# A change to a kernel

A Trainium2 kernel in raw Bass. Each change is traced through the code before it is run; then its result is given, and at the end why.

## The inputs

From the reference program:

~~~python
kernel_name = 'mk_xattn_ffn_d4_seqx_r4_a3c9ac'
~~~

The reference program's inputs, by name, type and shape:

~~~text
x: float32 [1, 2048, 256]
ctx_768: float32 [1, 1601, 192]
mask_BxS2_bf1: bool [1, 1601]
L0_xattn_Wq: float32 [256, 256]
L0_xattn_bq: float32 [256]
L0_xattn_Wkv: float32 [512, 192]
L0_xattn_bkv: float32 [512]
L0_xattn_Wo: float32 [256, 256]
L0_xattn_bo: float32 [256]
L0_ffn_gate_weight: float32 [16, 256]
L0_ffn_expert_up: float32 [16, 256, 128]
L0_ffn_expert_down: float32 [16, 128, 256]
L0_ffn_shared_up: float32 [256, 512]
L0_ffn_shared_down: float32 [512, 256]
L1_xattn_wq: float32 [256, 256]
L1_xattn_bq: float32 [256]
L1_xattn_wk: float32 [192, 256]
L1_xattn_bk: float32 [256]
L1_xattn_wv: float32 [192, 256]
L1_xattn_bv: float32 [256]
L1_xattn_wo: float32 [256, 256]
L1_xattn_bo: float32 [256]
L1_ffn_router_w: float32 [8, 256]
L1_ffn_w1: float32 [8, 1024, 256]
L1_ffn_b1: float32 [8, 1024]
L1_ffn_w2: float32 [8, 256, 1024]
L1_ffn_b2: float32 [8, 256]
L2_xattn_Wq: float32 [256, 256]
L2_xattn_bq: float32 [256]
L2_xattn_Wk: float32 [256, 192]
L2_xattn_bk: float32 [256]
L2_xattn_Wv: float32 [256, 192]
L2_xattn_bv: float32 [256]
L2_xattn_Wo: float32 [256, 256]
L2_xattn_bo: float32 [256]
L2_ffn_Wg: float32 [256, 8]
L2_ffn_bg: float32 [8]
L2_ffn_We: float32 [8, 256, 256]
L2_ffn_be: float32 [8, 256]
L3_xattn_Wq: float32 [256, 256]
L3_xattn_Wk: float32 [192, 256]
L3_xattn_Wv: float32 [192, 256]
L3_xattn_Wo: float32 [256, 256]
L3_ffn_router_w: float32 [256, 16]
L3_ffn_router_b: float32 [16]
L3_ffn_w_gate: float32 [16, 256, 352]
L3_ffn_w_up: float32 [16, 256, 352]
L3_ffn_w_down: float32 [16, 352, 256]
L3_ffn_sw_gate: float32 [256, 352]
L3_ffn_sw_up: float32 [256, 352]
L3_ffn_sw_down: float32 [352, 256]
~~~

## The kernel

This version passes the check below. Parts that the changes do not touch are left out, as marked.

~~~python
import concourse.bass as bass
from concourse import mybir
from contextlib import ExitStack
T, D, S, DC = 2048, 256, 1601, 192
P = 128
NT = T // P
Q = 512
NQ = T // Q
TPQ = Q // P
NK = (S + P - 1) // P
KREM = S - (NK - 1) * P
NG = 4
# ... lines 13 to 16 left out
CT = (CAP + P - 1) // P
CLAST = CAP - (CT - 1) * P
TILES = 2 * NT + 7
BEYOND = 8192.0
NF = 1024
EARLY = 3
RING = 8
# ... lines 24 to 32 left out
    def __init__(self, sem, n=0):
        self.sem, self.n, self.it, self.per, self.first = sem, n, None, 0, 0
# ... lines 35 to 41 left out
    def at(self, back=0):
        v = self.n - back
        assert v > 0, self.sem
        return v if self.it is None or self.per == 0 else (self.it - self.first) * self.per + v
# ... lines 46 to 48 left out
def side_schedule(g, hpg, first, last, queries=False):
# ... lines 50 to 73 left out
    at = {0: dict(aggr=20, root=21, norm=22, turn=24, query=26, split=28, first=33, per=2),
          2: dict(aggr=16, root=17, norm=18, turn=20, query=22, split=25, first=30, per=3)}[L]
# ... lines 76 to 85 left out
def projection_order(L, part):
    keys, values = [("key", u) for u in range(8)], [("value", v) for v in range(NK)]
# ... lines 88 to 92 left out
class Staging:
    def __init__(self, counts, landed):
        self.counts, self.landed = counts, landed
        self.last, self.n = [None, None], 0
    def take(self, kind):
        buf, before = self.n % 2, self.last[self.n % 2]
        self.n += 1
        self.counts[kind].step()
        self.landed[kind][buf].step(16)
        self.last[buf] = (self.counts[kind].sem, self.counts[kind].n,
                          self.landed[kind][buf].sem, self.landed[kind][buf].n)
        return buf, before
def build(nc, A, out):
# ... lines 106 to 116 left out
    with ctx:
        def sb(name, shape, dt=f32, stack=ctx):
            return stack.enter_context(nc.sbuf_tensor(name, shape, dt))
        def sem(name):
            return ctx.enter_context(nc.semaphore(name))
# ... lines 122 to 156 left out
        with att:
# ... lines 158 to 160 left out
            DEN = [sb(f"row_sum{i}", [32, 64], f32, att) for i in range(2)]
# ... lines 162 to 194 left out
        with tab:
# ... lines 196 to 211 left out
            TF = sb("tile_expert", [P, TILES], f32, rows_tab)
            TE = sb("tile_expert_i", [P, TILES], i32, rows_tab)
            TM = sb("tile_match", [P, TILES], f32, rows_tab)
            TB = sb("tile_match_bias", [P, TILES, 8], f32, rows_tab)
            BT = sb("tile_bias", [P, TILES, 8], f32, rows_tab)
            EH = sb("tile_expert_hot", [8, TILES], f32, rows_tab)
# ... lines 218 to 225 left out
            with routing:
                sb("skip_early", [P, EARLY, 4 * NF], f32, routing)
# ... lines 228 to 233 left out
                POS = sb("place", [P, NT, 16], f32, routing)
                B1 = sb("b1", [8, NF], f32, routing)
# ... lines 236 to 246 left out
            with all_l1:
                WA = sb("w_all", [P, 8, 2 * NF + NF // P * D], f32, all_l1)
            rows_tab.close()
        HA = xnT[:, 0, 0:NF]
        HB = xnT[:, 0, NF:2 * NF]
# ... lines 252 to 254 left out
        YT = [xnT[:, i // 4, i % 4 * 2 * D:(i % 4 + 1) * 2 * D].rearrange("p (r d) -> p r d", r=2) for i in range(RING)]
        PS = ctx.enter_context(nc.psum_tensor("ps", [P, 8, 512], f32))
# ... lines 257 to 272 left out
        s_v = sem("s_v")
# ... lines 274 to 310 left out
        s_gl = sem("s_gl")
# ... lines 312 to 318 left out
        s_ctc = sem("s_ctc")
        s_by = sem("s_by")
        s_w = [sem(f"s_w{i}") for i in range(2)]
        s_wx = [sem(f"s_wx{i}") for i in range(4)]
        s_h = sem("s_h")
        s_sg = sem("s_sg")
        s_hr = sem("s_hr")
        s_y = sem("s_y")
        s_yf = sem("s_yf")
        s_po = sem("s_po")
        s_oh = sem("s_oh")
# ... lines 330 to 335 stand in the diff
        s_tr = sem("s_tr")
        s_te = sem("s_te")
        s_yc = sem("s_yc")
        s_yd = [sem(f"s_yd{i}") for i in range(2)]
        s_yg = [sem(f"s_yg{i}") for i in range(RING)]
        s_we = [sem(f"s_we{e}") for e in range(8)]
        s_wr = sem("s_wr")
        s_ti = sem("s_ti")
        s_up = sem("s_up")
        s_uc = sem("s_uc")
        s_ut = sem("s_ut")
        s_ge = sem("s_ge")
        s_out = sem("s_out")
        HR_FREE, YF_FREE, Y_FREE = 4, 4, 2 * TPQ
# ... lines 350 to 361 left out
        ix0 = {1: 1, 3: 1 + 2 * NT + 1}
# ... lines 363 to 372 left out
        def _(sp):
# ... lines 374 to 377 left out
            staged = Staging({"key": Count(s_kp), "query": Count(s_qp)},
                             {"key": [Count(s) for s in s_kd], "query": [Count(s) for s in s_qd]})
# ... lines 380 to 413 left out
            def store_key_parts(u):
                buf, _ = staged.take("key")
# ... lines 416 to 422 left out
            def store_query_parts(c, m):
                buf, _ = staged.take("query")
# ... lines 425 to 496 left out
            for L in range(4):
                E = FFN[L]["E"]
                sp.dma_start(GW[:, L], A[f"gw{L}"].rearrange("(k p) e -> p k e", p=P),
                             allow_slow_non_contiguous=True).then_inc(s_gl, 16)
                if L >= 2:
                    sp.dma_start(GB[:, L, 0:E], A[f"gb{L}"].partition_broadcast(P)).then_inc(s_gl, 16)
# ... lines 503 to 517 left out
            for L in range(4):
# ... lines 519 to 570 left out
                if L == 2:
                    sp.dma_start(B2[:], A["b2_2"]).then_inc(s_gl, 16)
                def load_whole_expert(e):
                    sp.dma_start(WA[:, e, 0:2 * NF], A["up1"][e]).then_inc(s_we[e], 16)
                    sp.dma_start(WA[:, e, 2 * NF:], A["down1"][e]).then_inc(s_we[e], 16)
# ... lines 576 to 580 left out
                def load_answers(t):
                    src = y_rows.rearrange("(r t p) d -> t p r d", t=NT, p=P)[t]
                    sp.dma_start(YT[t % RING], src).then_inc(s_yg[t % RING], 16)
                def all_answers_stored():
                    for par in range(2):
                        yd[par].step(16 * (TILES - TILES // 2 if par == 0 else TILES // 2) if L == 1 else 8 * 16 * CT)
                        sp.wait_ge(s_yd[par], yd[par].at())
                if L == 1:
                    sp.dma_start(B1[:], A["b1"]).then_inc(s_gl, 16)
                    load_whole_expert(0)
                    store_normalized()
                    sp.dma_start(B2B[:], A["b2_1"].rearrange("e d -> (e d)").partition_broadcast(P)).then_inc(s_gl, 16)
                def load_expert(e, par):
                    def at(name):
                        return A[name][bass.ds(e, 1)].rearrange("a p x -> (a p) x")
# ... lines 596 to 627 left out
                        load_matrices(n)
                    store_max_rows(L + 1, 0)
                    for n in range(rows, loads):
                        load_matrices(n)
                    wf.step((20 if L == 0 else 4) * NT)
                elif L == 1:
                    next_keys()
                    for e in range(1, EARLY):
                        load_whole_expert(e)
                    sp.wait_ge(s_we[0], 32)
# ... lines 638 to 643 stand in the diff
                        load_whole_expert(e)
                    for e in range(1, 8):
                        sp.wait_ge(s_we[e], 32)
                        sp.sem_inc(s_wr, 1)
                    wf.step(TILES)
# ... lines 649 to 662 stand in the diff
                    store_normalized()
                    wf.step(NT)
                    sp.wait_ge(s_y, wf.at())
                    load_expert(1, 0)
                    with sp.Fori(1, 8) as i:
                        yc.loop(i, 1, 2 * CT)
                        for par in range(2):
                            yc.step(CT)
                            sp.wait_ge(s_yc, yc.at())
                            load_expert(i * 2 + par, 1 - par)
# ... lines 673 to 675 left out
                    for t in range(RING):
                        load_answers(t)
                    for c in range(NQ):
                        if c < 2:
                            for t in range(RING + c * TPQ, RING + (c + 1) * TPQ):
                                sp.wait_ge(s_ix, ix0[L] + 2 * (t - RING + 1))
                                load_answers(t)
                        sp.wait_ge(s_ix, ix0[L] + 2 * TPQ * (c + 1))
# ... lines 684 to 689 left out
        def _(pool):
# ... lines 691 to 696 left out
            staged = Staging({"key": Count(s_kp), "query": Count(s_qp)},
                             {"key": [Count(s) for s in s_kd], "query": [Count(s) for s in s_qd]})
# ... lines 699 to 716 left out
            def split_keys(u, buf):
                kc.step()
                kp.step()
                pool.wait_ge(s_kc, kc.at())
                split(QK[buf], QP[buf], min(Q, S - u % 4 * Q), s_kp)
            def split_queries():
                buf, before = staged.take("query")
# ... lines 724 to 743 left out
            for u in range(4):
                staged.take("key")
                kc.step()
                kp.step()
            for L in range(4):
                hpg = ATT[L]["hpg"]
                def clear_wide():
                    for wide in RDX:
                        link(pool.memset(wide[:], 0.0))
                    pool.sem_inc(s_tab, 1)
# ... lines 754 to 756 left out
                staged.take("query")
                staged.take("query")
# ... lines 759 to 796 left out
                else:
                    for d in range(1, NQ):
                        normalize_chunk(d, XNQ[d])
                    if L == 0:
                        pool.wait_ge(s_kp, kp.at())
                        for u in range(4, 8):
                            split_keys(u, staged.take("key")[0])
# ... lines 804 to 828 left out
                    link(pool.affine_select(out=less[:], in_=less[:], compare_op=ALU.is_gt, fill=0.0,
                                            base=0, pattern=[[1, 16], [-1, 16]], channel_multiplier=0))
                    pool.memset(ones[:], 1.0)
                    link(pool.memset(tri_f[:], 1.0))
                    link(pool.affine_select(out=tri_f[:], in_=tri_f[:], compare_op=ALU.is_gt, fill=0.0,
                                            base=0, pattern=[[1, P]], channel_multiplier=-1))
                for e in range(16):
                    pool.memset(first_place[:, e:e + 1], float(CT * P * e))
                link(pool.memset(count_up[:, 0:1], 0.0))
                for k in range(7):
                    link(pool.tensor_scalar(count_up[:, 1 << k:2 << k], count_up[:, 0:1 << k], float(1 << k), None, ALU.add))
# ... lines 840 to 847 stand in the diff
                    pool.memset(MP[:, 0, :], 0.0).then_inc(s_tab, 1)
                    for c in staged.landed["key"]:
                        pool.wait_ge(c.sem, c.at())
                    for g in range(NG):
                        load_keys(pool, L + 1, g)
                def gather(into, place, rows, done):
                    pool.indirect_dma_start(into, None, x_rows,
                                            bass.IndirectOffsetOnAxis(ap=INV[0:rows, place:place + 1], axis=0)).then_inc(done, 16)
                def scatter(answers, place, rows, done):
                    pool.indirect_dma_start(y_rows, bass.IndirectOffsetOnAxis(ap=DST[0:rows, place:place + 1], axis=0),
                                            answers, None, bounds_check=2 * T - 1, oob_is_err=False).then_inc(done, 16)
                if L in (1, 3):
                    pool.wait_ge(s_px, NQ * 16 * (1 if L == 1 else 2))
                    pool.wait_ge(s_ix, ix0[L])
                if L == 1:
                    def gather_tile(j):
                        gather(XE1[j % 2], j, P, s_xe[j % 2])
                    def scatter_tile(j):
                        yc.step()
                        pool.wait_ge(s_yc, yc.at())
# ... lines 868 to 873 stand in the diff
                        gather_tile(j)
                        if j >= 3:
                            scatter_tile(j - 3)
                    for j in range(TILES - 3, TILES):
                        scatter_tile(j)
                    tr.step(2)
                elif L == 3:
                    def rows_of(t):
                        return P if t < CT - 1 else CLAST
                    def gather_expert(e):
                        for t in range(CT):
# ... lines 885 to 902 left out
        def _(act):
            act.sem_inc(s_hr, HR_FREE)
            act.sem_inc(s_yf, YF_FREE)
            act.sem_inc(s_y, Y_FREE)
# ... lines 907 to 909 left out
            staged = Staging({"key": Count(s_kp), "query": Count(s_qp)},
                             {"key": [Count(s) for s in s_kd], "query": [Count(s) for s in s_qd]})
# ... lines 912 to 914 left out
            h, dn, hr = Count(s_h), Count(s_y, Y_FREE), Count(s_hr, HR_FREE)
# ... lines 916 to 928 left out
            def take(kind):
                buf, before = staged.take(kind)
                if before:
                    act.wait_ge(before[0], before[1])
                    act.wait_ge(before[2], before[3])
                return buf
            def copy_keys(u):
# ... lines 936 to 938 left out
                buf = take("key")
# ... lines 940 to 956 left out
            def copy_projections(L, part):
                for kind, n in projection_order(L, part):
                    if kind == "key":
# ... lines 960 to 962 left out
            def first_queries(scale):
# ... lines 964 to 966 left out
                for m in range(2):
                    qj.step()
                    act.wait_ge(s_qj, qj.at())
                    buf = take("query")
# ... lines 971 to 981 left out
            for L in range(4):
# ... lines 983 to 995 left out
                if L in AHEAD:
                    xt.step(NQ - 1)
                    for m in range(6):
                        staged.take("query")
                for d in range(1, NQ) if L not in AHEAD else []:
# ... lines 1001 to 1004 left out
                    for m in range(2):
                        qj.step()
                        act.wait_ge(s_qj, qj.at())
                        buf, before = staged.take("query")
# ... lines 1009 to 1077 left out
                elif L == 0:
                    at, _ = early_jobs(L, ATT[L + 1]["hpg"])
                    for n in range(len(dense_units(0))):
# ... lines 1081 to 1085 left out
                        act.activation(HTS[n % 2][:, 0, :], PS[:, n % 2, :], ACT.Silu).then_inc(s_hr, 1)
                        early_part(at, n)
                    hr.step(len(dense_units(0)))
                    root(TPQ, NT)
                elif L == 1:
                    act.wait_ge(s_bt, 1)
                    act.activation(BT[:].rearrange("p i q -> p q i"),
                                   PS[:, 5, 0:8 * TILES].rearrange("p (q i) -> p q i", q=8), ACT.Copy).then_inc(s_bd, 1)
                    act.wait_ge(s_bd, 1)
                    def gelu_tile(i, par):
                        ut.step()
                        act.wait_ge(s_ut, ut.at())
                        for q in range(NF // P):
# ... lines 1099 to 1101 left out
                    with act.Fori(0, TILES // 2) as i:
# ... lines 1103 to 1105 left out
                        ut.end(TILES // 2)
                    gelu_tile(TILES - 1, 0)
                    tr.step(TILES)
                    dn.step(TILES)
                    copy_projections(2, 1)
                else:
                    job = [0]
                    def silu_unit(rows, n):
                        h.step()
                        act.wait_ge(s_h, h.at())
                        if hr.n > 1:
                            act.wait_ge(s_hr, hr.at(1))
                        hr.step()
# ... lines 1119 to 1131 left out
                    loops = ((h, 2 * len(ft)), (hr, 2 * len(ft)), (tr, 2))
# ... lines 1133 to 1144 left out
        def _(dve):
# ... lines 1146 to 1150 left out
            staged = Staging({"key": Count(s_kp), "query": Count(s_qp)},
                             {"key": [Count(s) for s in s_kd], "query": [Count(s) for s in s_qd]})
# ... lines 1153 to 1155 left out
            gl = Count(s_gl)
            by = Count(s_by)
            h, sg, dn, y, yf = Count(s_h), Count(s_sg), Count(s_y, Y_FREE), Count(s_y, Y_FREE), Count(s_yf, YF_FREE)
            sf, rs_in = Count(s_sf), Count(s_dn)
            yd = [Count(q) for q in s_yd]
            ix, yg = Count(s_ix), [Count(q) for q in s_yg]
# ... lines 1162 to 1187 left out
            def statistics_ahead():
                statistics()
                dve.sem_inc(s_rs, 1)
# ... lines 1191 to 1217 left out
            for u in range(4):
                buf, _ = staged.take("key")
# ... lines 1220 to 1226 left out
            def attention_jobs(L):
# ... lines 1228 to 1231 left out
                def side(job, it):
# ... lines 1233 to 1243 left out
                    elif job[0] == "turn":
# ... lines 1245 to 1247 left out
                        dve.sem_inc(s_mn, 1)
# ... lines 1249 to 1256 left out
                    elif job[0] == "den":
                        odd = job[1] % 2
                        sums = PS[:, bank, :].rearrange("p (a w) -> p a w", w=pw)[:, :, dh - odd]
                        dve.reciprocal(RD[:, 0:nd], sums).then_inc(s_sf, 1)
                        dve.wait_ge(s_sf, sf.at())
                        dve.sem_inc(s_rl, 1)
# ... lines 1263 to 1268 left out
                    elif job[0] == "xturn":
                        _, d, half = job
                        dve.tensor_copy(xnT[:, half, d * Q:(d + 1) * Q], PS[:, bank, :]).then_inc(s_sf, 1)
                        if half == 1:
                            dve.wait_ge(s_sf, sf.at())
                            dve.sem_inc(s_xt, 1)
                    elif job[0] == "xquery":
                        m = job[2]
                        buf, before = staged.take("query")
# ... lines 1278 to 1281 left out
                        dve.sem_inc(s_qe, 1)
# ... lines 1283 to 1286 left out
                def invert_row_sums(g):
                    rs_in.step(32)
                    dve.wait_ge(s_dn, rs_in.at())
                    sums = DEN[g % 2][0:8 * hpg, :]
                    dve.reciprocal(sums, sums).then_inc(s_rd, 1)
# ... lines 1292 to 1296 left out
            def split_first_query():
                buf, _ = staged.take("query")
# ... lines 1299 to 1301 left out
            for L in range(4):
                a = ATT[L]
                dh, pw, hpg, nsub = a["dh"], a["pw"], a["hpg"], a["nsub"]
                if L not in AHEAD:
# ... lines 1306 to 1309 left out
                    for m in range(6):
                        staged.take("query")
                    if L == 0:
                        masks()
                        for u in range(4):
                            staged.take("key")
# ... lines 1316 to 1324 left out
                def iteration(it, first, last):
                    njob[0] = 0
                    for g in range(NG):
                        for k, slot in enumerate(side_schedule(g, hpg, first, last, L in AHEAD)):
# ... lines 1329 to 1334 left out
                            if L in AHEAD and first and g == 0 and k == 0:
                                deviations(TPQ, NT)
                                dve.sem_inc(s_rs, 1)
# ... lines 1338 to 1362 left out
                for u in range(8 if L < 3 else 0):
                    staged.take("key")
                gl.step({0: 6 * 16, 1: 32, 2: 16, 3: 0}[L])
                tab_ready.step()
                dve.wait_ge(s_tab, tab_ready.at())
                NB = TILES if L == 1 else 16 * CT
                nyt = [0]
                hjob = [0]
                def add_tile(t, e):
                    y.step()
                    dve.wait_ge(s_y, y.at())
                    if yf.n > 3:
                        dve.wait_ge(s_yf, yf.at(3))
                    yf.step()
# ... lines 1377 to 1379 left out
                    dve.scalar_tensor_tensor(X[:, t, :], PS[:, b, 0:D], c, X[:, t, :], ALU.mult, ALU.add).then_inc(s_yf, 1)
                def shared_product():
# ... lines 1382 to 1393 left out
                    dve.tensor_tensor(HT[c % 2][0:rows, t, :], SG[p][0:rows, :],
                                      PS[0:rows, 2 * p + 1, :], ALU.mult).then_inc(s_hr, 1)
# ... lines 1396 to 1411 left out
                def rank(z, out_, n):
# ... lines 1413 to 1416 left out
                    dve.memset(out_, 0.0)
                    dve.tensor_copy(back, count_up[:, 0:n].unsqueeze(1).to_broadcast([P, NT, n]))
                    c, last = later_greater(1)
                    link(last)
                    for d in range(1, n):
                        if L == 3 and d in (1, 5, 10, 15):
                            shared_product()
                        now = c
                        if d < n - 1:
                            c, _ = later_greater(d + 1)
# ... lines 1427 to 1433 stand in the diff
                    gb = GB[:, L, 0:E].unsqueeze(1).unsqueeze(1).to_broadcast([P, NQ, TPQ, E])
                    last = dve.tensor_tensor(into, tokens, gb, ALU.add)
                else:
                    last = dve.tensor_copy(into, tokens)
                link(last)
                if L > 0:
                    link(dve.reduce_max(R1[:], l, AX.X))
                    if L == 1:
                        rank(l, rk, E)
                    dve.tensor_tensor(l, l, wide(R1), ALU.subtract).then_inc(s_lc, 1)
# ... lines 1444 to 1487 left out
                else:
# ... lines 1489 to 1496 left out
                    if L == 3:
# ... lines 1498 to 1500 left out
                        dve.sem_inc(s_po, 1)
                        link(dve.tensor_tensor(cb, cb, wi, ALU.mult))
                        link(dve.tensor_scalar(wi, wi, -1.0, -BEYOND, ALU.add, ALU.mult))
                        link(dve.tensor_tensor(pos, pos, wi, ALU.add))
                    else:
                        big = BIG[0][:, 0:E, 0:NT]
                        link(dve.tensor_tensor(big, counted[:, NT].unsqueeze(2).to_broadcast([P, E, NT]),
                                               THR[:, 0:NT].unsqueeze(1).to_broadcast([P, E, NT]), ALU.is_gt))
                        link(dve.tensor_reduce(NE[:], big, AX.X, ALU.add))
                        big = BIG[0][:, 0:E, 0:E]
                        link(dve.tensor_tensor(big, NE[:].unsqueeze(1).to_broadcast([P, E, E]), less[:, 0:E, 0:E], ALU.mult))
                        link(dve.tensor_reduce(EB[:], big, AX.X, ALU.add))
# ... lines 1513 to 1521 stand in the diff
                        link(dve.tensor_tensor(GE[:, :, 0:NB + 1], IP[r][:].unsqueeze(2).to_broadcast([P, NT, NB + 1]),
                                               THR[:, 0:NB + 1].unsqueeze(1).to_broadcast([P, NT, NB + 1]), ALU.is_ge))
                        dve.tensor_tensor(HOTT[r][:, :, 2, 0:NB], GE[:, :, 0:NB], GE[:, :, 1:NB + 1], ALU.subtract)
                        link(dve.tensor_reduce(PT[:], GE[:, :, 1:NB + 1], AX.X, ALU.add))
                        link(dve.scalar_tensor_tensor(PW[:], PT[:], -float(P), IP[r][:], ALU.mult, ALU.add))
                    def hot_parts(r):
                        dve.tensor_tensor(HOTT[r][:, :, 0:2, 0:NB],
                                          HOTT[r][:, :, 2:3, 0:NB].to_broadcast([P, NT, 2, NB]),
                                          VALS[:].unsqueeze(3).to_broadcast([P, NT, 2, NB]), ALU.mult)
                    def hot_within(r):
                        dve.tensor_tensor(HOTW[r][:], count_up[:].unsqueeze(1).to_broadcast([P, NT, P]),
                                          PW[:].unsqueeze(2).to_broadcast([P, NT, P]), ALU.is_equal).then_inc(s_oh, 1)
                    def tiles_of_experts():
                        tb = TB[:]
                        link(dve.tensor_tensor(tb, count_up[:, 0:TILES].unsqueeze(2).to_broadcast([P, TILES, 8]),
                                               EE[:].unsqueeze(1).to_broadcast([P, TILES, 8]), ALU.is_ge))
                        link(dve.tensor_reduce(TF[:], tb, AX.X, ALU.add))
                        link(dve.tensor_scalar(TF[:], TF[:], 7.0, None, ALU.min))
# ... lines 1540 to 1546 stand in the diff
                        link(dve.scalar_tensor_tensor(tok, sums[:, 1], float(P), to, ALU.mult, ALU.add))
                        dve.tensor_scalar(un, tok, 0.0, BEYOND, ALU.is_equal, ALU.mult)
                        link(dve.scalar_tensor_tensor(to, sums[:, 2], float(T), tok, ALU.mult, ALU.add))
                        link(dve.tensor_scalar(tok, tok, -1.0, 0.0, ALU.add, ALU.max))
                        dve.tensor_copy(INV[:, 0:NB], tok)
                        link(dve.scalar_tensor_tensor(to, to, -1.0, un, ALU.add, ALU.add))
                        dve.tensor_copy(DST[:, 0:NB], to).then_inc(s_ix, 1)
                        ix.step()
# ... lines 1555 to 1570 stand in the diff
                        shared_product()
                        hot_within(1)
                        tile_of_place(0)
                        shared_product()
                        hot_parts(0)
                        shared_answers()
                        shared_product()
# ... lines 1578 to 1585 stand in the diff
                        by.step()
                        dve.wait_ge(s_by, by.at())
                        dve.tensor_tensor(X[:, t, :], X[:, t, :], PS[:, 4 + t % 4, 0:D], ALU.add).then_inc(s_yf, 1)
                        yf.step()
                def fetched(L):
                    for t in range(NT):
                        yg[t % RING].step(16)
                        dve.wait_ge(s_yg[t % RING], yg[t % RING].at())
                        for r in range(2):
                            if r == 1:
                                dve.wait_ge(s_ix, ix.at())
                            ix.step()
                            dve.scalar_tensor_tensor(X[:, t, :], YT[t % RING][:, r, :], WR[r][:, t:t + 1], X[:, t, :],
                                                     ALU.mult, ALU.add).then_inc(s_ix, 1)
                        if L == 1:
                            dve.wait_ge(s_ix, ix.at())
                            dve.bn_stats(stat[:, t, :], X[:, t, :])
                def add_unit(n):
                    e, c = dense_units(0)[n]
                    for i in range(TPQ):
                        t = c * TPQ + i
                        add_tile(t, 16 + e if e < 4 else e - 4)
                        if e == 19:
                            dve.wait_ge(s_yf, yf.at())
                            dve.bn_stats(stat[:, t, :], X[:, t, :]).then_inc(s_v, 1)
                            v.step()
                def add_pair(n):
# ... lines 1613 to 1615 left out
                    for k in range(2):
                        dve.wait_ge(s_yf, yf.at())
                        yf.step()
                        dve.scalar_tensor_tensor(X[:, t, :], PS[:, n % 4, k * D:(k + 1) * D],
                                                 comb[:, t, i * 2 + k:i * 2 + k + 1], X[:, t, :],
                                                 ALU.mult, ALU.add).then_inc(s_yf, 1)
                    if i == 3:
                        dve.wait_ge(s_yf, yf.at())
# ... lines 1624 to 1654 left out
                elif L == 1:
# ... lines 1656 to 1672 left out
                    dve.wait_ge(s_gl, gl.at())
# ... lines 1674 to 1680 left out
                    with dve.Fori(1, TILES // 2 - 1) as i:
# ... lines 1682 to 1688 left out
                        for c, p in loops:
                            c.end(TILES // 2 - 2)
                    copy_rows(0)
                    for par in range(2):
                        copy_hidden()
                        copy_answers(TILES - 3 + par, par, False)
                    copy_answers(TILES - 1, 0, False)
                    dn.step(TILES)
# ... lines 1697 to 1700 left out
                else:
# ... lines 1702 to 1710 left out
                    def products(par):
                        for t, rows in enumerate(ft):
# ... lines 1713 to 1718 left out
                            dve.tensor_tensor(HT[par][0:rows, t, 0:CAP], SG[p][0:rows, 0:CAP],
                                              PS[0:rows, 2 * p + 1, 0:CAP], ALU.mult).then_inc(s_hr, 1)
# ... lines 1721 to 1737 left out
        def _(pe):
            fences = [0]
            mm = pe.matmul
# ... lines 1741 to 1746 left out
            gl, cb, ctc, yf = Count(s_gl), Count(s_cb), Count(s_ctc), Count(s_yf, YF_FREE)
            lt = Count(s_lt)
            w, hr = [Count(s) for s in s_w], Count(s_hr, HR_FREE)
# ... lines 1750 to 1768 left out
            def logits(L):
                for k in range(2):
                    for c in range(NQ):
                        last = mm(PS[32 * c:32 * (c + 1), 5, :], GW[:, L, k, :], xnT[:, k, c * Q:(c + 1) * Q],
# ... lines 1773 to 1780 left out
            def project_key_half(u, fresh, k):
# ... lines 1782 to 1784 left out
                if k == 0:
# ... lines 1786 to 1788 left out
                    mm(o, WK0[:, cols], C0[:, c * Q:c * Q + n], start=True, stop=False)
                else:
                    mm(o, WK1[:, cols], C1[:, c * Q:c * Q + n], start=False, stop=True).then_inc(s_kj, 1)
# ... lines 1792 to 1794 left out
            def project_value(v, fresh):
# ... lines 1796 to 1802 left out
                mm(o, C0[:, ks_], WV0[:], start=True, stop=False)
                mm(o, C1[:, ks_], WV1[:], start=False, stop=True).then_inc(s_vj, 1)
            def project_next(L, part, between=None):
# ... lines 1806 to 1809 left out
                for kind, n in projection_order(L, part):
                    if kind == "key":
# ... lines 1812 to 1816 left out
            def project_query(bank, c, m):
                cols = slice(m * P, (m + 1) * P)
                mm(PS[:, bank, :], WQ[:, 0, cols], xnT[:, 0, c * Q:(c + 1) * Q], start=True, stop=False)
                return mm(PS[:, bank, :], WQ[:, 1, cols], xnT[:, 1, c * Q:(c + 1) * Q], start=False, stop=True)
# ... lines 1821 to 1834 left out
            def attention_jobs(L):
# ... lines 1836 to 1842 left out
                def side(job):
# ... lines 1844 to 1875 left out
                    if job[0] == "max":
                        _, g, u, c = job
                        j, qt = u // TPQ, u % TPQ
                        last = mm(PS[:, bank, 0:CK[c]], QS[g][0:97, slot_of(j), qt * P:(qt + 1) * P],
# ... lines 1880 to 1895 left out
                    else:
                        for h in range(2):
                            i = 2 * job[1] + h
                            for a in range(NG // 2):
                                last = mm(PS[:, bank, h * D:(h + 1) * D], OT[:, a, i * P:(i + 1) * P], WO[:, a, :],
                                          start=a == 0, stop=a == NG // 2 - 1)
                    last.then_inc(s_sj, 1)
                def scores(g, k, j, i):
# ... lines 1904 to 1910 left out
                    for sub in range(nsub):
                        rows = 100 if sub == 0 else 96
                        last = mm(PS[0:r, b + i, :], KS[0:rows, (g * hpg + jj) * nsub + sub, k * P:k * P + r],
# ... lines 1914 to 1917 left out
                def weigh(g, k):
                    r = key_rows(k)
                    for j in range(npair):
                        use.step()
                        pe.wait_ge(s_pr, use.at())
                        for i in range(2):
                            jj = 2 * j + i
                            last = mm(PS[pw * jj:pw * jj + pw, 4, :],
# ... lines 1926 to 1941 left out
                def query_ahead(d, m, k):
# ... lines 1943 to 1950 left out
                    last = mm(PS[:, 2 + m, :], WQ[:, k, m * P:(m + 1) * P], xnT[:, k, d * Q:(d + 1) * Q],
# ... lines 1952 to 1955 left out
            for L in range(4):
# ... lines 1957 to 1967 left out
                else:
                    njob, side, scores, weigh, turn_ahead, query_ahead = early
                    pe.wait_ge(s_yf, yf.at())
                    qe.step(6)
                behind = []
                for kind, u in projection_order(0, 1) if L == 0 else []:
                    behind += [("key", (u, 0)), ("key", (u, 1))] if kind == "key" else [("value", u)]
# ... lines 1975 to 1981 left out
                for n, job in enumerate(jobs):
                    side(job)
                    if n % every == every - 1 and behind:
                        kind, u = behind.pop(0)
                        if kind == "key":
# ... lines 1987 to 2030 left out
                gl.step({0: 6 * 16, 1: 32, 2: 16, 3: 0}[L])
                if L == 0:
                    pe.wait_ge(s_gl, gl.at())
                turn_tokens()
                logits(L)
                def positions(bank):
# ... lines 2037 to 2040 left out
                    mm(o[:, 1:NT + 1], ones[:], sl[:, 0:1].to_broadcast([P, NT, E]), start=True, stop=False)
                    mm(o[:, 0:1], tri[:], sl[:, 0:1], start=False, stop=False)
                    mm(o[:, 1:NT], tri[:], sl[:, 1:NT], start=False, stop=False)
                    for t in range(1, NT):
                        last = mm(o[:, t + 1:NT + 1], ones[:], sl[:, t:t + 1].to_broadcast([P, NT - t, E]),
                                  start=False, stop=t == NT - 1)
                    last.then_inc(s_by, 1)
                def tokens_at_places(bank):
                    nb = TILES if L == 1 else 16 * CT
                    for r in (1, 0):
                        pe.wait_ge(s_oh, (0 if L == 1 else 2) + 2 - r)
                        v = 2 + r
                        for t in range(NT):
                            last = mm(PS[:, bank, 0:v * nb].rearrange("p (v a) -> p v a", v=v), HOTW[r][:, t, :],
                                      HOTT[r][:, t, 0:v, 0:nb], start=r == 1 and t == 0, stop=r == 0 and t == NT - 1)
# ... lines 2056 to 2061 stand in the diff
                if L in (1, 2):
                    pe.wait_ge(s_gl, gl.at())
# ... lines 2064 to 2076 stand in the diff
                            pe.wait_ge(s_ctc, ctc.at(1))
                        ctc.step()
                        for i in range(TPQ):
                            last = pe.transpose(PS[0:8, c % 2, i * P:(i + 1) * P], comb[:, c * TPQ + i, 0:8], ident[:])
                        last.then_inc(s_ct, 1)
                    pe.wait_ge(s_ctc, ctc.at())
                    for t in range(NT):
                        if yf.n > 3:
                            pe.wait_ge(s_yf, yf.at(3))
                        yf.step()
                        mm(PS[:, 4 + t % 4, 0:D], combT_small[:, t * P:(t + 1) * P], B2[:], start=True, stop=True).then_inc(s_by, 1)
                hj, yj = [0], [0]
                def expert(par):
# ... lines 2090 to 2094 left out
                    for c in range(NQ + 1):
                        if c < NQ:
                            at = 0
                            for t, rows in enumerate(ft):
                                pe.wait_ge(s_hr, hr.at(1))
                                banks = [(2 * (hj[0] % 2), 0), (2 * (hj[0] % 2) + 1, F)]
                                hr.step()
                                hj[0] += 1
                                for b, off in banks:
                                    for k in range(2):
                                        last = mm(PS[0:rows, b, :], up[:, k, off + at:off + at + rows],
                                                  xnT[:, k, c * Q:(c + 1) * Q], start=k == 0, stop=k == 1)
                                at += rows
# ... lines 2108 to 2116 stand in the diff
                                pe.wait_ge(s_hr, hr.at(lag))
                            for i in range(TPQ):
                                if yf.n > 3:
# ... lines 2120 to 2125 stand in the diff
                                for t, rows in enumerate(ft):
                                    last = mm(PS[:, b, 0:D], HT[(c - 1) % 2][0:rows, t, i * P:(i + 1) * P],
                                              WD[par][0:rows, t, :], start=t == 0, stop=t == len(ft) - 1)
                                last.then_inc(s_y, 1)
                def up_unit(n):
                    e, c = dense_units(0)[n]
                    load = n if n < 20 else 20 + (n - 20) // 3
                    if c < 2:
                        wx[load % 4].step(16)
                        pe.wait_ge(s_wx[load % 4], wx[load % 4].at())
                    pe.wait_ge(s_hr, hr.at(1))
                    hr.step()
                    up = weight_slot(load)[0].rearrange("p (k f) -> p k f", k=2)
                    for k in range(2):
                        last = mm(PS[:, n % 2, :], up[:, k, :], xnT[:, k, c * Q:(c + 1) * Q], start=k == 0, stop=k == 1)
                    last.then_inc(s_h, 1)
                def down_unit(n, lag):
                    load = n if n < 20 else 20 + (n - 20) // 3
                    pe.wait_ge(s_hr, hr.at(lag))
                    for i in range(TPQ):
                        pe.wait_ge(s_yf, yf.at(2))
                        yf.step()
                        mm(PS[:, 2 + yj[0] % 3, 0:D], HTS[n % 2][:, 0, i * P:(i + 1) * P], weight_slot(load)[1],
                           start=True, stop=True).then_inc(s_y, 1)
                        yj[0] += 1
                def pair_unit(n):
# ... lines 2152 to 2156 left out
                    pe.wait_ge(s_yf, yf.at(6))
                    yf.step(2)
                    for k in range(2):
                        last = mm(PS[:, n % 4, :], xnT[:, k, t * P:(t + 1) * P],
                                  WUS[i % 2][:, k * 512:(k + 1) * 512], start=k == 0, stop=k == 1)
                    last.then_inc(s_y, 1)
                if L in (0, 2):
                    early = attention_jobs(L + 1)
                    at, slots = early_jobs(L, ATT[L + 1]["hpg"])
                    if L == 2:
                        pe.wait_ge(s_yf, yf.at())
# ... lines 2168 to 2184 left out
                elif L == 1:
# ... lines 2186 to 2193 left out
                    def project(e, par, ahead=1):
# ... lines 2195 to 2199 left out
                        for half in range(2):
                            for k in range(2):
                                w1 = WA[:, bass.ds(e, 1), k * NF + half * 512:k * NF + (half + 1) * 512]
                                last = mm(PS[:, half, :], XT1[par][:, k * P:(k + 1) * P],
                                          w1.rearrange("p a f -> p (a f)"), start=k == 0, stop=k == 1)
                            last.then_inc(s_up, 1)
                    def turn_hidden():
# ... lines 2207 to 2210 left out
                        for q in range(NF // P):
                            if q == NF // P // 2:
                                pe.wait_ge(s_uc, uc.at())
                            last = pe.transpose(PS[:, 2 + q // 4, q % 4 * P:(q % 4 + 1) * P],
                                                HA[:, q * P:(q + 1) * P], ident[:])
                        last.then_inc(s_ut, 1)
                    def answer(e, par):
                        pe.wait_ge(s_ge, ge.at())
                        for q in range(NF // P):
                            w2 = WA[:, bass.ds(e, 1), 2 * NF + q * D:2 * NF + (q + 1) * D]
                            last = mm(PS[:, 4 + par, 0:D], HB[:, q * P:(q + 1) * P],
                                      w2.rearrange("p a f -> p (a f)"), start=q == 0, stop=q == NF // P - 1)
                        last.then_inc(s_y, 1)
                    def expert_of(i):
# ... lines 2225 to 2230 stand in the diff
                        loops = [(xe[0], 16), (xe[1], 16), (te, 2), (uc, 4), (ge, 2)]
                        for c, p in loops:
                            c.loop(i, 1, p)
                        for par in range(2):
                            before, now = expert_of(i * 2 - 2 + par), expert_of(i * 2 - 1 + par)
                            rows_in(par)
                            project(now, 1 - par)
                            answer(before, par)
                            turn_hidden()
                        for c, p in loops:
                            c.end(TILES // 2 - 1)
                    for j in range(TILES - 2, TILES):
                        before, now = expert_of(j - 1), expert_of(j)
                        if j == TILES - 2:
                            rows_in(0)
                        project(now, j % 2, TILES - 1 - j)
                        answer(before, (j - 1) % 2)
                        turn_hidden()
                    answer(expert_of(TILES - 1), 0)
                    yc.step(TILES)
# ... lines 2251 to 2253 left out
                else:
                    nw = 48
                    expert(0)
                    pe.wait_ge(s_yf, yf.at())
# ... lines 2258 to 2269 left out
                    def hidden(par):
# ... lines 2271 to 2276 left out
                        for t, rows in enumerate(ft):
                            pe.wait_ge(s_hr, hr.at(1))
                            hr.step()
                            b = 2 * (hj[0] % 2)
                            hj[0] += 1
                            for v in range(2):
                                for k in range(2):
                                    last = mm(PS[0:rows, b + v, 0:CAP], up[:, k, v * F + at:v * F + at + rows],
# ... lines 2285 to 2287 left out
                    def answer(par):
                        pe.wait_ge(s_hr, hr.at())
                        for t in range(CT):
# ... lines 2291 to 2294 left out
                            for q, rows in enumerate(ft):
                                last = mm(PS[0:r, 4 + t % 2, 0:D], HT[par][0:rows, q, t * P:t * P + r],
# ... lines 2297 to 2303 left out
                    with pe.Fori(1, 8) as i:
                        loops = [(hr, 2 * len(ft)), (w[0], nw), (w[1], nw), (xe[0], 16 * CT), (xe[1], 16 * CT),
# ... lines 2306 to 2317 left out
def kernel(x, ctx_768, mask_BxS2_bf1, **w):
# ... lines 2319 to 2343 left out
    for L in range(4):
# ... lines 2345 to 2348 left out
    for L in range(4):
# ... lines 2350 to 2355 left out
    a["b1"] = w["L1_ffn_b1"].reshape(8, NF)
# ... lines 2357 to 2375 left out
~~~

## The check

Each version is built for the chip and then run in the instruction-level simulator with its race detector on. The run must end, and the outputs must be finite and agree with the reference within bounds. A version can fail by a data race, a semaphore race, a deadlock, NaN or inf, wrong values, a read of memory that it has not written, or a refusal by the build. The simulator fills memory that was never written with NaN and refuses most reads of bytes that still belong to an earlier tile. The race detector takes semaphore waits and drains, with what follows from them, as order. Queue order serves between TensorE's matmuls and transposes, except in the row-tile case below; on another engine it does not order a compute instruction's write after an earlier compute instruction's read, whatever the distance. It also counts as data races, when nothing orders them, two engines on one PSUM bank and 32-partition quadrant, reads included; two matmuls from different row tiles of one tiling mode into one bank and quadrant; and two Pool instructions in which different Q7 cores both read or both write the same 16 partitions, the cores being counted from each operand's start partition. A wait on an engine's compute instruction covers its earlier compute instructions. Most reads of SBUF or PSUM bytes last written under another tensor's name are refused, padding included.

## Change 1, to the kernel above

~~~diff
--- before.py
+++ after.py
@@ -330,6 +330,7 @@
         s_in1 = sem("s_in1")
         s_bt = sem("s_bt")
         s_bd = sem("s_bd")
+        s_wt = sem("s_wt")
         s_ix = sem("s_ix")
         s_px = sem("s_px")
         s_xe = [sem(f"s_xe{i}") for i in range(2)]
@@ -638,6 +639,7 @@
                     sp.sem_inc(s_wr, 1)
                     sp.wait_ge(s_ix, ix0[L])
                     sp.wait_ge(s_bd, 1)
+                    sp.wait_ge(s_wt, 1)
                     sp.wait_ge(s_px, NQ * 16)
                     wait_landed(kd)
                     for e in range(EARLY, 8):
@@ -649,14 +651,13 @@
                     yc.step(TILES)
                     tr.step(TILES)
                     all_answers_stored()
-                    for t in range(RING):
+                    for t in range(NT):
+                        if t >= RING:
+                            sp.wait_ge(s_ix, ix0[L] + 2 * (t - RING + 1))
                         load_answers(t)
                     load_constant_rows(2)
                     for g in range(NG):
                         load_keys(sp, 2, g)
-                    for t in range(RING, NT):
-                        sp.wait_ge(s_ix, ix0[L] + 2 * (t - RING + 1))
-                        load_answers(t)
                 else:
                     load_expert(16, 0)
                     load_expert(0, 1)
@@ -840,8 +841,11 @@
                 pool.memset(comb[:], 1.0).then_inc(s_tab, 1)
                 if L == 2:
                     clear_values(3)
-                if L < 3:
+                if L in (0, 2):
                     for u in range(8):
+                        split_keys(u, staged.take("key")[0])
+                if L == 1:
+                    for u in range(6):
                         split_keys(u, staged.take("key")[0])
                 if L in (0, 2):
                     pool.wait_ge(s_xt, xt.at())
@@ -868,6 +872,8 @@
                         scatter(YE1[j % 2], j, P, s_yd[j % 2])
                     gather_tile(0)
                     gather_tile(1)
+                    for u in range(6, 8):
+                        split_keys(u, staged.take("key")[0])
                     for j in range(2, TILES):
                         tr.step()
                         pool.wait_ge(s_tr, tr.at())
@@ -1427,7 +1433,8 @@
                         dve.tensor_tensor(out_[:, :, 0:n - d], out_[:, :, 0:n - d], now, ALU.add)
                         link(dve.tensor_tensor(back[:, :, d:n], back[:, :, d:n], now, ALU.subtract))
                     link(dve.tensor_tensor(out_, out_, back, ALU.add))
-                dve.wait_ge(s_gl, gl.at())
+                if L != 1:
+                    dve.wait_ge(s_gl, gl.at())
                 tokens = PS[:, 4, :].rearrange("p (i c e) -> p c i e", i=TPQ, c=NQ)[:, :, :, 0:E]
                 into = l.rearrange("p (c i) e -> p c i e", c=NQ)
                 if L >= 2:
@@ -1513,9 +1520,10 @@
                         link(dve.tensor_tensor(EE[:], EB[:], NE[:], ALU.add))
                         link(dve.tensor_scalar(EB[:], EB[:], float(P), None, ALU.mult))
                         link(dve.tensor_tensor(pos, counted[:, 0:NT], EB[:].unsqueeze(1).to_broadcast([P, NT, E]), ALU.add))
-                    def place_and_weight(r):
+                    def place(r):
                         link(dve.scalar_tensor_tensor(mt, rk, float(r), pos, ALU.is_equal, ALU.mult))
                         link(dve.tensor_reduce(IP[r][:], mt, AX.X, ALU.add))
+                    def weight(r):
                         link(dve.scalar_tensor_tensor(mt, rk, float(r), cb, ALU.is_equal, ALU.mult))
                         link(dve.tensor_reduce(WR[r][:], mt, AX.X, ALU.add))
                     def tile_of_place(r):
@@ -1540,7 +1548,7 @@
                         dve.tensor_copy(TE[:], TF[:])
                         dve.tensor_scalar(EH[:], TF[0:8, :], COL[0:8, 0:1], None, ALU.is_equal).then_inc(s_ti, 1)
                     def tokens_of_places():
-                        sums = PS[:, 7 if L == 1 else 0, 0:3 * NB].rearrange("p (v a) -> p v a", v=3)
+                        sums = PS[:, 7, 0:3 * NB].rearrange("p (v a) -> p v a", v=3)
                         to, tok, un = TO[:, 0:NB], TOK[:, 0:NB], UNUSED[:, 0:NB]
                         dve.wait_ge(s_in1, {1: 1, 3: 2}[L])
                         link(dve.tensor_copy(to, sums[:, 0]))
@@ -1555,16 +1563,19 @@
                         dve.wait_ge(s_ix, ix.at())
                     if L == 1:
                         for r in (1, 0):
-                            place_and_weight(r)
+                            place(r)
                             tile_of_place(r)
                             hot_parts(r)
                             hot_within(r)
+                        tokens_of_places()
                         tiles_of_experts()
-                        tokens_of_places()
+                        weight(0)
+                        weight(1)
+                        dve.sem_inc(s_wt, 1)
                     else:
-                        place_and_weight(1)
+                        place(1)
                         shared_answers()
-                        place_and_weight(0)
+                        place(0)
                         shared_product()
                         tile_of_place(1)
                         hot_parts(1)
@@ -1578,8 +1589,10 @@
                         hot_within(0)
                         shared_product()
                         shared_product()
+                        tokens_of_places()
                         shared_answers()
-                        tokens_of_places()
+                        weight(0)
+                        weight(1)
                         shared_answers()
                 if L == 2:
                     for t in range(NT):
@@ -2056,6 +2069,8 @@
                     last.then_inc(s_in1, 1)
                 if L < 3:
                     project_next(L + 1, 0, positions if L == 1 else None)
+                    if L == 1:
+                        tokens_at_places(7)
                     pe.wait_ge(s_kc, kc.at())
                     if L != 1:
                         pe.wait_ge(s_vc, vc.at())
@@ -2064,13 +2079,6 @@
                 if L in (0, 2):
                     cb.step()
                     pe.wait_ge(s_cb, cb.at())
-                if L == 1:
-                    tokens_at_places(7)
-                    pe.wait_ge(s_ti, 1)
-                    for q in range(NF // P):
-                        last = mm(PS[:, 5, q * TILES:(q + 1) * TILES], B1[:, q * P:(q + 1) * P], EH[:],
-                                  start=True, stop=True)
-                    last.then_inc(s_bt, 1)
                 if L == 2:
                     for c in range(NQ):
                         if ctc.n > 1:
@@ -2108,9 +2116,9 @@
                                 last.then_inc(s_h, 1)
                         if L == 3 and c == 1:
                             positions(7)
-                        if L == 3 and c == NQ:
-                            pe.wait_ge(s_hr, hr.at())
-                            tokens_at_places(0)
+                        if L == 3 and c == NQ - 1:
+                            pe.wait_ge(s_yf, yf.at())
+                            tokens_at_places(7)
                         if c >= 1:
                             lag = len(ft) if c < NQ else 0
                             if hr.n > lag:
@@ -2120,6 +2128,8 @@
                                     pe.wait_ge(s_yf, yf.at(3))
                                 if L == 3 and c == 1 and i == 3:
                                     pe.wait_ge(s_po, 1)
+                                if L == 3 and c == NQ - 1 and i == 3:
+                                    pe.wait_ge(s_ix, ix0[L])
                                 yf.step()
                                 b = 4 + yj[0] % 4
                                 yj[0] += 1
@@ -2225,6 +2235,11 @@
                         return pe.value_load(TE[0:1, bass.ds(i, 1)], min_val=0, max_val=7)
                     rows_in(0)
                     rows_in(1)
+                    pe.wait_ge(s_ti, 1)
+                    for q in range(NF // P):
+                        last = mm(PS[:, 5, q * TILES:(q + 1) * TILES], B1[:, q * P:(q + 1) * P], EH[:],
+                                  start=True, stop=True)
+                    last.then_inc(s_bt, 1)
                     project(expert_of(0), 0)
                     turn_hidden()
                     with pe.Fori(1, TILES // 2) as i:
~~~

### Trace

1. Inventory, in diff order.
   - New semaphore `s_wt`.
   - SP waits `s_wt >= 1` before experts 3..7 are loaded into `WA`.
   - SP issues all 16 `load_answers` ahead of the layer 2 constant rows and keys.
   - Pool at L=1 splits keys 0..5, then issues two gathers, then splits 6 and 7.
   - DVE drops its early `s_gl` wait at L=1.
   - `place_and_weight` becomes `place` (writes `IP`) and `weight` (writes `WR`).
   - `tokens_of_places` reads bank 7 in both layers.
   - DVE order changes in L=1 and L=3.
   - PE at L=1 runs `tokens_at_places(7)` before its `s_kc` wait, and the bias matmuls into bank 5 move behind `rows_in(1)`.
   - PE at L=3 runs `tokens_at_places(7)` at c=3, with waits on `s_yf` and `s_ix`.

2. `s_wt` and the overlay. `skip_early` covers experts 0..2 of `WA`, so `B1`, `POS` and their neighbours lie under experts 3..7. Who still reads them when SP loads? `weight` is made of `link(...)` instructions, and `dve.sem_inc(s_wt, 1)` follows the last. The body of `link` is left out; its use elsewhere on dependent pairs shows that it waits. `B1` and `EH` are read by the bias matmuls: `s_bt`, then ACT, then `s_bd`, which SP awaits. `tiles_of_experts` no longer precedes `s_ix = 1`, yet its last write raises `s_ti`, which PE awaits before `s_bt`. SP therefore has all three orders.

3. Answers in `YT`. For t=8 SP waits `s_ix >= 1 + 2*1 = 3`, the two adds of t=0, before `YT[0]` is rewritten. For t=12 it waits for 11, the adds of t=4. For t=15 it waits for 17, the adds of t=7. Could `fetched(1)` need the keys now loaded later? Its waits are `s_yg` and its own `s_ix` only, and each `s_yg` is fed by `load_answers`. No cycle arises.

4. Pool split at L=1. Does delaying keys 6 and 7 block anyone that Pool waits for?
   - ACT `take("key")` for key 6 needs the split and landing of key 4; key 7 needs key 5. Both are among the first six.
   - PE can then finish its projections and reach `tokens_at_places`. DVE raises `s_ix` to 1.
   - Pool waits `s_px` (the normalized store is issued before `next_keys()`), gathers twice, then splits 6 and 7.
   - SP `next_keys()` stalls on those two parts, then loads experts 1 and 2 and raises `s_wr`. PE needs `s_wr` only in `project`.

   Apart from the key stores of `next_keys()`, the two gathers need nothing from SP after `store_normalized`. Staging takes stay at eight keys, in order, with no query take between, so the buffer parity 0 and 1 for keys 6 and 7 is unchanged. The alias behind `XE1` is in left-out lines.

5. `s_gl` on DVE. At L=1 the tokens take the branch `last = dve.tensor_copy(into, tokens)`, since `GB` is used only for `L >= 2`. `B2B` is covered by the later `dve.wait_ge(s_gl, gl.at())` in the L=1 branch. PE still waits `s_gl` (`if L in (1, 2)`) before it reads `B1`. Whether that wait also ordered scratch reuse cannot be read from the printed lines; DVE still waits `s_tab` first.

6. L=1 data through the split. `place` writes `mt` and reduces it with a link; `weight` rewrites `mt` after `tokens_of_places` waited for its own `s_ix`. `rk` and `cb` must now outlive `HOTT[0]` and `HOTW[0]`. They already had to outlive `HOTT[1]` and `GE`. No printed line aliases them. `WR` is next read in `fetched`, behind a linked reduce.

7. L=1 PE. `tokens_at_places` waits `s_oh >= 1` and then 2, both from `hot_within`. DVE reaches them after `positions`, which is run inside `project_next`. Is bank 7 still being copied by ACT as a key bank? The `s_kc` wait now comes later, and the banks of `project_key_half` are left out. This stays an open risk. Positions, if they lie in bank 7, are read before `s_oh` is raised.

8. Bias matmuls. `rows_in(0)` and `rows_in(1)` need the gathers, which depend on `s_ix` and not on `s_ti`. `expert_of(0)`, the first `TE` read, follows `pe.wait_ge(s_ti, 1)`. The TE copy sits before the EH write on DVE, so the wait covers it. Bank 5 is read by ACT before its first gelu. `answer` writes bank 5 only with par=1, behind `s_ge`. Could PE hang in `rows_in(1)`? Likely not, since it needs only the gathers; the printed reader of `BT`'s semaphore is ACT, and DVE's lines there are partly left out.

9. L=3 banks. Down answers use `b = 4 + yj[0] % 4`, four per chunk, so i=3 is bank 7.
   - c=1: `positions(7)`, then at i=3 a wait on `s_po`.
   - c=3: `pe.wait_ge(s_yf, yf.at())` covers the eight adds of chunks 0 and 1, so the last DVE read of bank 7 is over. Then the token sums are written.
   - i=0..2 go to banks 4, 5 and 6. At i=3 PE waits `s_ix >= 34`, and `ix0[3] = 1 + 32 + 1 = 34` is raised after DVE has read bank 7.

   The Trainium skill, page "PSUM — Partial Sum Buffer", has collisions counted by bank and quadrant whatever the address. Here every pair on bank 7 is separated by a wait. The `start` that clears the bank meets no open group there.

10. L=3 progress. Printed products are 4 in `rank` and 6 after it, so 12 in all with three row tiles; two lie in left-out lines. DVE order near the end: product 9, `hot_parts(0)`, answers of chunk 1, product 10, `hot_within(0)`, products 11 and 12, `tokens_of_places`, answers of chunk 2, weights, answers of chunk 3. PE at c=3 issues up unit 12 once product 10 is done, waits for the adds of chunk 1 (done before product 10), then `s_oh` 3 and 4. Products 11 and 12 need only up units already issued. The down units have `hr.at(3)`, product 9. At i=3 `yf.at(3)` asks only for the eight finished adds, and `s_ix` 34 comes before DVE wants chunk 2. No cycle. The removed `hr.at()` wait is matched by lag 0 at c=4.

11. L=3 weights now follow `s_ix = 34`, which frees Pool to gather. Their inputs `rk`, `cb`, `mt` would suffer only if gather targets shared their bytes, and no printed line says so. The `mt` writes follow linked reads.

12. Weighing: every counted wait agrees, and no certain fault appears. The riskiest new access is PE's write of bank 7 at c=3 of L=3, closed by `pe.wait_ge(s_yf, yf.at())` before it and `pe.wait_ge(s_ix, ix0[L])` after it. The remaining doubt is bank 7 against ACT's key copies at L=1, a possible data race. The forecast is a pass.

Verdict before the run: it passes the check (chance of passing: 73 in 100).

### Result

The version passed the check. It also gave the right result on a Trainium2 chip.

## Why change 1 passed

A near version failed with a data race:

~~~text
RaceCondition: Single-core race (core 0)
WRITE(w_all) without proper synchronization with prior op READ(turned_l) which is DVE instruction #2873, but this WRITE is only synchronized with DVE instructions through #2870. The current op is SDMA packets on HWDGE queue of SP (qSPDynamicHW) engines 0,1,2,3,4,5,6,7,8,9,10,11,12,13,14,15 (#664 on engine 0).
[cut]
~~~

From that version to this one:

~~~diff
--- before.py
+++ after.py
@@ -331,4 +331,5 @@
         s_bt = sem("s_bt")
         s_bd = sem("s_bd")
+        s_wt = sem("s_wt")
         s_ix = sem("s_ix")
         s_px = sem("s_px")
@@ -639,4 +640,5 @@
                     sp.wait_ge(s_ix, ix0[L])
                     sp.wait_ge(s_bd, 1)
+                    sp.wait_ge(s_wt, 1)
                     sp.wait_ge(s_px, NQ * 16)
                     wait_landed(kd)
@@ -1570,4 +1572,5 @@
                         weight(0)
                         weight(1)
+                        dve.sem_inc(s_wt, 1)
                     else:
                         place(1)
~~~

The place where it could most easily have broken is the overlay in SBUF. `skip_early` keeps room for `EARLY` = 3 experts of `4 * NF` floats, so the L=1 routing buffers lie where `WA` takes experts 3 to 7. SP loads those after waits on `s_ix` and `s_bd`.

The change puts `weight(0)` and `weight(1)` after `tokens_of_places()`, which raises `s_ix`, and after `tiles_of_experts()`, which raises `s_ti`. PE's bias matmuls and ACT's copy carry `s_ti` on to `s_bd`. Neither wait therefore covers the weight reads. `dve.sem_inc(s_wt, 1)` after the last linked reduce and `sp.wait_ge(s_wt, 1)` before the loads cover them.

The near version lacks exactly these lines and the declaration. Its message names a DMA write of `w_all` on SP's queue against DVE read #2873 of `turned_l`, with order only through #2870. Likely #2870 belongs to `tiles_of_experts` and #2873 to a weight step; the message prints no source line. In the kernel before the change, `place_and_weight` ran wholly before the increment of `s_ix`, so that wait protected the reads. The rule, from the check's text and the message: only waits and drains, with what follows from them, order the DMA's write after the read.

The trace in hindsight. The forecast was right. Step 2 decided it: it named the overlay, saw that `weight` needs its own order, and closed it with `s_wt`. Step 8 says "the printed reader of `BT`'s semaphore is ACT"; `s_bd` is also awaited by SP in `sp.wait_ge(s_bd, 1)`, as step 2 itself says. Step 12 ranks bank 7 at L=3 as the riskiest access, while the near version's run broke on `w_all`. The recount of 34 for `ix0[3]`, of 3, 11 and 17 for the answers and of 12 products agrees. Steps 2, 4, 7, 8 and 10 rested partly on left-out bodies. The pass settles, for the check, the open doubts of step 7 on bank 7 and of steps 5, 6 and 11 on scratch reuse.

To carry over. When reads are moved behind the semaphore increment that lets a DMA overwrite an overlaid buffer, check that another wait on the DMA's issuing engine covers the last moved read.
